# A change to a kernel

A Trainium2 kernel in raw Bass. Each change is traced through the code before it is run; then its result is given, and at the end why.

## The inputs

The reference program's inputs, by name, type and shape:

~~~text
x: float32 [3125, 256]
src: int32 [100000]
dst: int32 [100000]
edge_attr_3: float32 [100000, 3]
edge_attr_4: float32 [100000, 4]
edge_attr_8: float32 [100000, 8]
edge_weight: float32 [100000]
L0_gnn_W6: float32 [256, 256]
L0_gnn_b6: float32 [256]
L0_gnn_W7: float32 [256, 256]
L0_gnn_b7: float32 [256]
L0_gnn_Wp: float32 [256, 256]
L0_gnn_bp: float32 [256]
L1_gnn_w1_s: float32 [64, 64]
L1_gnn_w1_v: float32 [64, 64]
L1_gnn_wsc_s: float32 [64, 64]
L1_gnn_wsc_v: float32 [64, 64]
L1_gnn_w2_s: float32 [128, 64]
L1_gnn_w2_v: float32 [128, 64]
L1_gnn_fc_w1: float32 [8, 64]
L1_gnn_fc_w2: float32 [64, 64]
L1_gnn_fc_w3: float32 [64, 256]
L1_gnn_g_s: float32 [64]
L1_gnn_g_v: float32 [64]
L2_gnn_W: float32 [256, 256]
L2_gnn_a_src: float32 [8, 32]
L2_gnn_a_dst: float32 [8, 32]
L2_gnn_edge_W: float32 [256, 3]
L2_gnn_edge_b: float32 [256]
L2_gnn_bias: float32 [256]
L3_gnn_W: float32 [256, 256]
L3_gnn_b: float32 [256]
~~~

## The kernel

This version passes the check below. Parts that the changes do not touch are left out, as marked.

~~~python
from contextlib import ExitStack
import numpy as np
import concourse.bass as bass
from concourse import mybir
F32, I32, BF16 = mybir.dt.float32, mybir.dt.int32, mybir.dt.bfloat16
ALU, ACT, AX = mybir.AluOpType, mybir.ActivationFunctionType, mybir.AxisListType
def up(n, m):
    return -(-n // m) * m
P = 128
N, E, D = 3125, 100000, 256
NB = -(-N // P)
NPAD = NB * P
LAST = N - (NB - 1) * P
BJ = 16
EJ = up(-(-E // P), BJ)
EF = E - (P - 1) * EJ
PADS = EJ - EF
H, HD = 8, 32
MUL = 64
NCD = up((E + (P - 1) * NB) // P, 8)
GS = 2
NUS = up((E + (GS * P - 1) * NB) // (GS * P), 16)
NCS = NUS * GS
RD, RS = 8, 16
D_IDX, D_DL, D_W, D_EA, D_ONE, D_DST = 0, 1, 2, 3, 6, 7
NO_DST = 4095.0
S_IDX, S_SL, S_SH, S_EA = 0, 1, 2, 6
TW = D + H
BIG = float(2.0 ** 100)
# ... lines 30 to 33 left out
    def n(self, k):
        return self.base + k
# ... lines 36 to 40 left out
    def s(self, c, ring):
        return self.sems[c % ring]
    def n(self, c, ring):
        return self.base[c % ring] + 16 * (c // ring + 1)
# ... lines 45 to 47 left out
class Numbers:
    def __init__(self, eng, regs, row, top):
        self.eng, self.regs, self.row, self.top, self.first = eng, regs, row, top, None
    def at(self, i):
# ... lines 52 to 54 left out
        return self.eng.snap(self.regs[i % 16], min_val=0, max_val=self.top)
def program(nc, t, out):
    with ExitStack() as ctx:
        v, a, pe, g, sp = nc.vector, nc.scalar, nc.tensor, nc.gpsimd, nc.sync
# ... lines 59 to 63 left out
        def again(old, count):
            new = Signal(old.s)
            new.over(old.base + count)
            return new
# ... lines 68 to 73 left out
        ps = [ctx.enter_context(nc.psum_tensor(f"bank{i}", [P, 512], F32))[:, :] for i in range(8)]
        rec_d_dram, rec_s_dram = dram("rec_d", (P * NCD + PADS, RD)), dram("rec_s", (P * NCS + PADS, RS))
        key_dram = dram("key_dram", (EJ, P))
# ... lines 77 to 80 left out
        weights_dram = dram("weights_dram", (NCS, P, D))
        din_dram = dram("din_dram", (NB, P))
        ew_dram = dram("ew_dram", (4, D))
        JD, JS = up(NCD, P) // P, up(NUS, P) // P
        blk_d_dram, blk_s_dram = dram("blk_d_dram", (P, JD), I32), dram("blk_s_dram", (P, JS), I32)
        dl_dram, ea_dram = dram("dl_dram", (NCD, P), BF16), dram("ea_dram", (9, NCD, P), BF16)
        ident, iota = sb("ident", P), sb("iota", P)
        lane = sb("lane", 1)
        rec_d = sb("rec_d_sb", NCD * RD)
        big = sb("big", NCS * RS)
        acc = sb("acc", 2 * NCD * H)
        x = sb("x_res", NB * D)
        norm = sb("norm", max(NCD, NCS))
        idx_s, sl_s = sb("idx_s", NCS, I32), sb("sl_s", NCS)
# ... lines 95 to 110 left out
        def lanes(col, n, k):
            return col.rearrange("p (n o) -> p n o", o=1).to_broadcast([col.shape[0], n, k])
        def rows(row, n, k):
            return row.rearrange("p (o k) -> p o k", o=1).to_broadcast([row.shape[0], n, k])
        def two(name):
            return t[name].rearrange("(k p) n -> p k n", p=P)
        def everywhere(name, n):
            return t[name].rearrange("(o n) -> o n", o=1).to_broadcast([P, n])
        def by_rank(table):
            rows_in = table.shape[0] - PADS
            return table[0:rows_in].rearrange("(p c) r -> p (c r)", p=P)
# ... lines 122 to 142 left out
        NBATCH = EJ // BJ
# ... lines 144 to 151 left out
        ranked_hot, step_done, prefix_kept = (again(blocks_hot, 2 * NBATCH), again(blocks_counted, NBATCH),
                                                signal("prefix_kept"))
        lanes_turned, lanes_hot = signal("lanes_turned"), signal("lanes_hot")
        picks_done, bcast_used = signal("picks_done"), again(blocks_summed, NBATCH)
        rows_ready, fields_staged = signal("rows_ready"), signal("fields_staged")
        bcast_in = slots("bcast_in", 2)
        numbers_ready, numbers_out, numbers_in = signal("numbers_ready"), signal("numbers_out"), signal("numbers_in")
        scattered_s, scattered_d, deg_kept = signal("scattered_s"), signal("scattered_d"), signal("degrees_kept")
# ... lines 160 to 174 left out
        snap = [take((BJ + 1) * NB).rearrange("p (j k) -> p j k", j=BJ + 1) for _ in range(2)]
        hot_b = [h.rearrange("p j k -> p (j k)") for h in hot_hi]
        behind = snap[0][:, 0:BJ, :].rearrange("p j k -> p (j k)")
# ... lines 178 to 188 left out
        cnt_lo = [[r.bitcast(BF16).rearrange("p (j k) -> p j k", j=BJ) for r in half[0:2]]
                  for half in (cnt_first, cnt_second)]
        cnt_w = [[r.bitcast(BF16).rearrange("p (j s k) -> p j s k", j=BJ, s=4) for r in half[2:4]]
                 for half in (cnt_first, cnt_second)]
        stage_s = acc[:, 0:EJ * RS].rearrange("p (j r) -> p j r", r=RS)
        stage_d = x[:, 0:EJ * RD].rearrange("p (j r) -> p j r", r=RD)
        bcast = [cut(ring, k * BJ * P, BJ * P, BJ, P) for k in range(2)]
# ... lines 196 to 202 left out
        earlier = ring[:, o:o + 4 * BJ]
# ... lines 204 to 213 left out
        HT = BJ // 2
        lane_hot = [[cut(wts, k * HT * P, HT * P, HT, P) for k in range(2)],
                    [r.rearrange("p (j e) -> p j e", j=HT) for r in cnt_first[0:2]]]
        left = wts[:, 0:EJ]
        o = 2 * HT * P
        ident_b, ones_b, at_or_behind = (wts[:, o + k * P // 2:o + (k + 1) * P // 2].bitcast(BF16) for k in range(3))
        base = wts[:, o + 3 * P // 2:o + 3 * P // 2 + NB]
        hot_bank = [ps[bank].bitcast(BF16) for bank in (1, 7)]
        key_bank, pick_bank = [ps[1], ps[6]], [ps[4], ps[6]]
        iota_p, lower_p = ps[5][:, 0:P], ps[5][:, P:2 * P]
        counts = [ps[6][:, 0:4 * NB], ps[0][:, 0:4 * NB]]
        ones, before = small[:, 0:P], small[:, P:2 * P]
        o = 2 * P
        nodes, start = small[:, o:o + NB], small[:, o + NB:o + 2 * NB]
        o += 2 * NB
# ... lines 229 to 233 left out
        pad_s, pad_d = sl_s[:, 0:NCS], norm[:, 0:NCD]
        counted = ring[:, 0:JD * NB]
        number_s, number_d = deg_d[:, 0:JS], deg_d[:, JS:JS + JD]
# ... lines 237 to 242 stand in the diff
            g.iota(lane, [[0, 1]], base=0, channel_multiplier=1,
                   allow_small_or_imprecise_dtypes=True).then_inc(made.s, 1)
            g.memset(pad_s, 0.0).then_inc(made.s, 1)
            g.memset(pad_d, 0.0).then_inc(made.s, 1)
            g.wait_ge(made.s, 4)
            g.memset(pad_s.rearrange("p (c r) -> p c r", r=RS)[:, :, S_SL], -1.0).then_inc(made.s, 1)
# ... lines 249 to 255 left out
            for k, (stage, table, landed) in enumerate(((stage_s, rec_s_dram, scattered_s),
                                                        (stage_d, rec_d_dram, scattered_d))):
                g.wait_ge(fields_staged.s, k + 1)
                for j in range(EJ):
                    if k == 0 and j % EH == 0:
                        g.wait_ge(attrs_staged.s, 4 * (j // EH + 1))
                    if j % BJ == 0:
                        g.wait_ge(rows_ready.s, k * NBATCH + j // BJ + 1)
# ... lines 264 to 278 left out
        def prepare_sync():
# ... lines 280 to 286 left out
            sp.dma_start(rec_s_dram[0:P * NCS].rearrange("(p n c) r -> p n (c r)", p=P, n=RS),
                         rows(pad_s, RS, NCS)).then_inc(prefilled.s, 16)
# ... lines 289 to 293 left out
                    load_lanes(buf.rearrange("p j k -> p (j k)"), name, part * EH, EH, attrs_in)
            sp.wait_ge(key_kept.s, 1)
            sp.dma_start(key_dram[0:6 * P].rearrange("(g j) p -> j g p", g=6),
# ... lines 297 to 308 stand in the diff
                sp.dma_start(table, buf).then_inc(numbers_out.s, 16)
                sp.wait_ge(numbers_out.s, 16 * (n + 1))
                sp.dma_start(row[0:1, 0:length], table.rearrange("(o p) j -> o (p j)", o=1)).then_inc(numbers_in.s, 16)
        def prepare_scalar():
# ... lines 313 to 315 left out
            for part in range(QUARTERS):
                js = slice(part * EH, (part + 1) * EH)
                landed += 16 * 3 * (3 if part * EH < EF else 2)
                a.wait_ge(attrs_in.s, landed)
                a.copy(stage_s[:, js, S_SH:S_SH + 4], ea4_raw).then_inc(attrs_staged.s, 1)
                a.copy(stage_s[:, js, S_EA:S_EA + 8], ea8_raw).then_inc(attrs_staged.s, 1)
                a.copy(stage_d[:, js, D_EA:D_EA + 3], ea3_raw).then_inc(attrs_staged.s, 1)
# ... lines 323 to 333 stand in the diff
                pe.matmul(ps[0][:, 0:BJ * NB], ones_b, hot_b[b % 2],
                          start=(b == 0), stop=(b == NBATCH - 1)).then_inc(blocks_counted.s, 1)
        def places_tensor(b):
            pe.wait_ge(blocks_hot.s, NBATCH + b + 1)
            if b >= 2:
                pe.wait_ge(rows_ready.s, b - 1)
# ... lines 340 to 342 left out
        def count_tensor(b):
            for k in range(2):
                pe.wait_ge(counted_hot.s, 2 * b + k + 1)
                for q in range(BJ):
                    ins = pe.matmul(counts[k], cnt_lo[b % 2][k][:, q, :],
                                    cnt_w[b % 2][k][:, q].rearrange("p s k -> p (s k)"),
                                    start=(b == 0 and q == 0), stop=(b == NBATCH - 1 and q == BJ - 1))
# ... lines 350 to 355 left out
        def rank_tensor(b):
            nk = BJ + 1
            pe.wait_ge(ranked_hot.s, ranked_hot.n(b + 1))
# ... lines 359 to 365 stand in the diff
                pe.matmul(bank[:, (q + 1) * NB:nk * NB].rearrange("p (j k) -> p j k", j=BJ - q),
                          hot_lo[b % 2][:, q, :], rows(hot_hi[b % 4][:, q, :], BJ - q, NB),
                          start=False, stop=(q == BJ - 1))
            if b >= 1:
                pe.wait_ge(lanes_hot.s, b)
            for half in range(2):
                for q in range(HT):
                    ins = pe.transpose(hot_bank[half][:, q * P:(q + 1) * P], hot_lo[b % 2][:, half * HT + q, :],
                                       ident_b)
            ins.then_inc(step_done.s, 1)
        def pick_tensor(b):
            pe.wait_ge(prefix_kept.s, b + 1)
            pe.wait_ge(lanes_hot.s, b + 1)
            pe.wait_ge(rows_ready.s, NBATCH + max(0, b - 1))
            for q in range(BJ):
                ins = pe.matmul(pick_bank[b % 2][:, q * NB:(q + 1) * NB], lane_hot[b % 2][q // HT][:, q % HT, :],
                                snap[b % 2][:, q, :], start=True, stop=True)
            return ins
        def prepare_tensor():
            pe.wait_ge(consts.s, 2)
            blocks_tensor()
            pe.wait_ge(keys_ready.s, 1)
            for q in range(7):
                width = min(P, EJ - q * P)
                ins = pe.transpose(key_bank[q // 4][0:width, (q % 4) * P:(q % 4 + 1) * P],
                                   key_f[:, q * P:q * P + width], ident)
            ins.then_inc(key_turned.s, 1)
            for b in range(NBATCH + 2):
                if b < NBATCH:
# ... lines 395 to 397 left out
                if b >= 2:
                    ins = count_tensor(b - 2)
                    if b - 2 in (NBATCH - 3, NBATCH - 1):
                        ins.then_inc(counted_used.s, 1)
            start_tensor()
            pe.wait_ge(rows_ready.s, NBATCH)
            for b in range(NBATCH + 1):
                if b < NBATCH:
# ... lines 406 to 412 stand in the diff
        def blocks_vector(b, pass_i):
            at_b = pass_i * NBATCH + b
# ... lines 415 to 421 left out
        def block_starts_vector():
            v.wait_ge(blocks_counted.s, NBATCH)
            drained(v.tensor_reduce(units, ps[0][:, 0:BJ * NB].rearrange("p (k j) -> p k j", k=NB), AX.X, ALU.add))
            unit_starts(GS * P, units, ends_s)
            drained(v.tensor_scalar(base, firsts, float(GS * P), None, ALU.mult))
        def block_places_vector(b):
            js = slice(b * BJ, (b + 1) * BJ)
# ... lines 429 to 435 left out
            table_rows(0, js, b, NCS)
        def count_vector(k, b):
            js, hi = slice(b * BJ, (b + 1) * BJ), hot_hi[2 + k]
            v.tensor_tensor(cnt_lo[b % 2][k], rows(iota_p, BJ, P), lanes(key_lo[k][:, js], BJ, P), ALU.is_equal)
            drained(v.tensor_tensor(hi, rows(iota_p[:, 0:NB], BJ, NB), lanes(key_hi[k][:, js], BJ, NB), ALU.is_equal))
            v.tensor_tensor(cnt_w[b % 2][k], hi.rearrange("p j (o k) -> p j o k", o=1).to_broadcast([P, BJ, 4, NB]),
                            w_part[:, :, js].rearrange("p s (j o) -> p j s o", o=1).to_broadcast([P, BJ, 4, NB]),
# ... lines 443 to 447 left out
        def unit_starts(unit, counted_edges, ends):
            drained(v.tensor_scalar(units_i, counted_edges, float(unit - 1), None, ALU.add))
            drained(v.tensor_scalar(units_i, units_i, unit.bit_length() - 1, None, ALU.logical_shift_right))
            drained(v.tensor_copy(units, units_i))
            drained(v.tensor_tensor_scan(ends, units, zeros.to_broadcast([P, NB]), 0.0, ALU.add, ALU.add))
            drained(v.tensor_tensor(firsts, ends, units, ALU.subtract))
        def start_vector():
# ... lines 455 to 458 left out
            drained(v.tensor_scalar(start, firsts, float(P), None, ALU.mult))
            v.tensor_tensor(start, start, ps[0][:, 4 * NB:5 * NB], ALU.add).then_inc(start_ready.s, 1)
        def rank_vector(b):
            js = slice(b * BJ, (b + 1) * BJ)
            if b >= 2:
                v.wait_ge(step_done.s, step_done.n(b - 1))
# ... lines 465 to 467 left out
            v.wait_ge(bcast_in.s(b, 2), bcast_in.n(b, 2))
            for q in range(BJ):
                at_q = (b % 4) * BJ + q
                ins = v.scalar_tensor_tensor(out=bcast[b % 2][:, q, :], in0=bcast[b % 2][:, q, :],
                                             scalar=key_f[:, b * BJ + q:b * BJ + q + 1], in1=lower_p,
                                             op0=ALU.is_equal, op1=ALU.mult, accum_out=earlier[:, at_q:at_q + 1])
            ins.then_inc(bcast_used.s, 1)
        def rows_vector(b):
            v.drain()
            v.wait_ge(step_done.s, step_done.n(min(b + 3, NBATCH + 1)))
            drained(v.tensor_tensor(picked_rows, hot_hi[b % 4],
                                   pick_bank[b % 2][:, 0:BJ * NB].rearrange("p (j k) -> p j k", j=BJ), ALU.mult))
            drained(v.tensor_reduce(place, picked_rows, AX.X, ALU.add))
            drained(v.tensor_tensor(place, place, earlier[:, (b % 4) * BJ:(b % 4 + 1) * BJ], ALU.add))
            table_rows(1, slice(b * BJ, (b + 1) * BJ), b, NCD)
        def table_rows(k, js, b, chunks):
            drained(v.tensor_copy(place_i, place))
# ... lines 485 to 489 left out
            if padded < BJ:
                n = BJ - padded
                drained(v.tensor_scalar(place[:, 0:n], iota[:, 0:n], float(P * chunks + b * BJ + padded - EF), pad_lane,
                                       ALU.add, ALU.mult))
                drained(v.tensor_tensor(place_hi[:, padded:BJ], place_hi[:, padded:BJ], place[:, 0:n], ALU.add))
            v.scalar_tensor_tensor(out=row_of[k][:, js], in0=place_lo, scalar=float(chunks), in1=place_hi,
                                   op0=ALU.mult, op1=ALU.add).then_inc(rows_ready.s, 1)
        def bucket_numbers(nb, j, number, ends, out_i):
# ... lines 498 to 500 left out
            return v.tensor_scalar(out_i[:, 0:j], bucket_of[:, 0:j], float(nb - 1), None, ALU.min)
# ... lines 502 to 517 left out
        def prepare_vector():
# ... lines 519 to 528 left out
            v.tensor_scalar(ident, iota, lane[:, 0:1], None, ALU.is_equal)
            v.tensor_scalar(before, iota, lane[:, 0:1], None, ALU.is_gt)
            v.tensor_scalar(at_or_behind, iota, lane[:, 0:1], -1.0, ALU.is_le, ALU.mult)
            v.tensor_scalar(pad_lane, lane, float(P - 1), None, ALU.is_equal)
# ... lines 533 to 538 left out
            for b in range(NBATCH):
# ... lines 540 to 550 left out
            for q in range(7):
                width = min(P, EJ - q * P)
                ins = v.tensor_copy(turned_key[0:width, q * P:(q + 1) * P],
                                    key_bank[q // 4][0:width, (q % 4) * P:(q % 4 + 1) * P])
            ins.then_inc(key_kept.s, 1)
            for b in range(NBATCH + 2):
                if b < NBATCH:
                    blocks_vector(b, 1)
                if 1 <= b <= NBATCH:
# ... lines 560 to 562 left out
                if b == NBATCH + 1:
# ... lines 564 to 566 left out
                        count_vector(k, b - 2)
            v.wait_ge(counted_used.s, 2)
            degrees_vector(0, deg_s)
            degrees_vector(1, deg_d_first)
            start_vector()
# ... lines 572 to 577 stand in the diff
            bucket_numbers(NB, JS, number_s, ends_s, bucket_i).then_inc(numbers_ready.s, 1)
            v.drain()
            bucket_numbers(NB, JD, number_d, ends_d, block_i).then_inc(numbers_ready.s, 1)
            v.drain()
            v.tensor_copy(deg_d, deg_d_first)
            v.drain().then_inc(deg_kept.s, 1)
        o = 0
        rec_b = cut(acc, o, 3 * P, 3, P)
        o += 3 * P
        rec_t = cut(acc, o, 2 * P, 2, P)
        o += 2 * P
        h1 = cut(acc, o, 2 * 512, 2, 512)
        o += 2 * 512
        h2 = cut(acc, o, 2 * 512, 2, 512)
        o += 2 * 512
        RW = 16
        w_out = cut(acc, o, RW * D, RW, D)
        o += RW * D
        fc1 = cut(acc, o, 512, 4, P)
        o += 512
        fc2, fc3 = acc[:, o:o + P], acc[:, o + P:o + P + D]
# ... lines 599 to 602 left out
        fc_zeroed, fc_in, fc_scaled = signal("fc_zeroed"), signal("fc_in"), signal("fc_scaled")
        rec_b_in, w_stored = slots("rec_b_in", 3), slots("w_stored", 2)
        rec_turned, rec_kept = signal("rec_turned"), signal("rec_kept")
        first_done, first_act = signal("first_done"), signal("first_act")
        second_done, second_act = signal("second_done"), signal("second_act")
# ... lines 608 to 614 stand in the diff
            v.wait_ge(fc_in.s, 16 * 18)
# ... lines 616 to 624 stand in the diff
                sp.dma_start(fc1[k * RS + S_EA:k * RS + S_EA + 8, k // 2, (k % 2) * MUL:(k % 2) * MUL + MUL],
                             t["L1_gnn_fc_w1"]).then_inc(fc_in.s, 16)
            for k in range(2):
                sp.dma_start(fc2[k * MUL:(k + 1) * MUL, k * MUL:(k + 1) * MUL],
                             t["L1_gnn_fc_w2"]).then_inc(fc_in.s, 16)
# ... lines 630 to 738 stand in the diff
        v.wait_ge(numbers_in.s, 32)
        meet()
# ... lines 741 to 777 left out
        def linear_tensor(view, weight, width=D):
            for n in range(NB + 2):
                if n < NB:
                    if n >= 4:
                        pe.wait_ge(col_kept.s, col_kept.n(n - 3))
                    for k in range(2):
                        ins = pe.transpose(ps[n % 4][:, k * P:(k + 1) * P], view[:, n, k * P:(k + 1) * P], ident)
# ... lines 785 to 794 left out
        def linear_keep(b):
# ... lines 796 to 798 left out
            a.copy(turned[:, b % 4, :], ps[b % 4][:, 0:D]).then_inc(col_kept.s, 1)
# ... lines 800 to 827 left out
        NT = up(NCD, P) // P
# ... lines 829 to 836 left out
        def rows_tensor():
            pe.wait_ge(rec_in.s, 16)
            for f, where in enumerate(row_fields):
                for g_i in range(NT):
                    c0 = last_chunk(g_i)
                    ins = pe.transpose(ps[2 * f + g_i // 4][:, g_i % 4 * P:(g_i % 4 + 1) * P],
                                       recd3[:, c0:c0 + P, where], ident)
                ins.then_inc(rows_turned.s, 1)
        def rows_vector_parts():
            for f in range(4):
# ... lines 847 to 851 left out
                for lo, hi, bank in halves:
                    ins = v.tensor_copy(part[:, 0, lo:hi], bank[:, 0:hi - lo])
                then_v(ins)
                if f < 3:
                    for lo, hi, bank in halves:
                        ins = v.tensor_tensor(row_left[:, lo:hi], bank[:, 0:hi - lo], part[:, 0, lo:hi], ALU.subtract)
# ... lines 858 to 873 left out
        def first_sync():
# ... lines 875 to 880 left out
            sp.dma_start(rec_d, by_rank(rec_d_dram)).then_inc(rec_in.s, 16)
# ... lines 882 to 950 left out
        def first_scalar():
            for n in range(NCD + 12):
# ... lines 953 to 959 left out
                if c >= 0:
# ... lines 961 to 966 left out
                    ins = a.mul(onehot[:, c % 16, :], dst_hot[c // 8 % 4][:, c % 8, :], norm[:, c:c + 1])
# ... lines 968 to 1052 left out
        def second_sync():
            sp.wait_ge(table_out.s, table_out.n(0))
            sp.dma_start(big[:, 0:NCS * RS], by_rank(rec_s_dram)).then_inc(rec_in.s, 16)
# ... lines 1056 to 1122 left out
        def y_scalar():
            for b in range(NB):
# ... lines 1125 to 1127 left out
                a.copy(turned1[0:MUL, b % 2, :], ps[b % 2][0:MUL, :]).then_inc(col_kept.s, 1)
# ... lines 1129 to 1167 left out
        def third_sync():
# ... lines 1169 to 1175 left out
            for c in range(NCS):
                if c >= W1:
                    sp.wait_ge(mixed.s, c - W1 + 1)
                sp.dma_start(w_rows[:, c % W1, :], weights_dram[c]).then_inc(w_rows_in.s(c, W1), 16)
# ... lines 1180 to 1199 left out
        def third_scalar():
            a.wait_ge(keys_kept.s, 1)
            for n in range(NCS + 7):
# ... lines 1203 to 1213 left out
                if 0 <= c < NCS:
# ... lines 1215 to 1218 left out
                    if c % 4 == 3:
                        then_a(ins)
                        a.activation(hot, hot, ACT.Relu, bias=1.0, scale=-1.0).then_inc(hot_made.s, 1)
# ... lines 1222 to 1301 left out
        def output_scalar():
            root_scalar(dn)
            for n in range(NB + 2):
                if n < NB:
# ... lines 1306 to 1309 left out
                    a.copy(turned_x[0:MUL, n % 2, :], ps[4 * (n % 2) + 1][0:MUL, :]).then_inc(col_kept.s, 1)
# ... lines 1311 to 1413 left out
        def attention_scalar():
            for n in range(NB + 3):
# ... lines 1416 to 1418 left out
                if b >= 0:
                    a.wait_ge(col_product.s, col_product.n(b + 1))
                    a.copy(source[:, b, :], ps[4 + b % 4][:, 0:TW])
                    a.copy(heads[:, b, 0, :], ps[4 + b % 4][:, H:LW2]).then_inc(source_kept.s, 1)
            a.drain().then_inc(table_ready.s, 1)
            a.wait_ge(ends_spread.s, ends_spread.n(1))
            for k, buf in enumerate((first_bc, last_bc)):
                for half in range(2):
                    a.copy(buf[:, half * CH:(half + 1) * CH], ps[2 * k + half][:, 0:CH]).then_inc(ends_kept.s, 1)
        def attention_vector():
# ... lines 1429 to 1461 left out
            for j in range(3):
                rows_j = slice(j * 32, j * 32 + 32)
# ... lines 1464 to 1469 left out
        def attention_constants_vector():
            v.tensor_reduce(ones_row, ident[:, 9:9 + 3 * 32].rearrange("p (j k) -> p j k", j=3)[:, :, 0], AX.X, ALU.add)
# ... lines 1472 to 1493 left out
            then_v(v.tensor_reduce(hmask, ident.rearrange("p (c h) -> p h c", h=H), AX.X, ALU.add))
            v.tensor_reduce(cmask, ident.rearrange("p (c h) -> p c h", h=H), AX.X, ALU.add)
# ... lines 1496 to 1508 left out
        both = cut(ring, o, 2 * P, 2, P)
# ... lines 1510 to 1521 left out
        hots_made, heads_done, enc_done = again(mixed, NCS), again(dotted, NCS), again(reduced, NCS)
        made_heads, added_logits = again(scaled_y, NCS), again(mids_v, NUS)
        logits_kept, logits_turned, turns_made = again(rec_turned, NG), again(rec_kept, NG), again(first_done, NG)
        turns_kept, maxed, max_turned = again(first_act, NG), again(second_done, NG), again(second_act, NG)
        picked_ends, max_kept = again(third_done, NCS), again(w_kept, NCS)
        nodes_spread, enc_kept = again(rows_ready, 2 * NBATCH), again(hot_made, 0)
# ... lines 1528 to 1536 left out
        def logits_sync():
            for n in range(-16, NCD):
                if n % 16 == 0:
                    i = n // 16 + 1
                    if i < NBT:
# ... lines 1542 to 1544 left out
                        sp.dma_start(hot_n[:, i % 3, 0:nc_i * P], dl_dram[16 * i:16 * i + nc_i]
                                     .rearrange("(o c) e -> o (c e)", o=1).to_broadcast([P, nc_i * P])
# ... lines 1547 to 1567 left out
        def logits_tensor():
            blk = Numbers(pe, regs_t, blk_d_row, NB - 1)
            pe.wait_ge(consts_made.s, consts_made.n(1))
            for n in range(NCD + 24):
# ... lines 1572 to 1597 left out
                for i in range(NBT):
                    end = min(16 * i + 15, NCD - 1)
                    parts = in_batch(i) * H
                    if n == end + 4:
# ... lines 1602 to 1604 left out
                        pe.transpose(ps[5][0:parts, 0:P], alpha[:, 16 * i:16 * i + parts // H, :]
                                     .rearrange("p c h -> p (c h)"), ident).then_inc(logits_turned.s, 1)
                    if n == end + 12:
# ... lines 1608 to 1610 left out
                        pe.transpose(ps[7][:, 0:parts], both[0:parts, i % 2, :], ident[0:parts, 0:parts])
# ... lines 1612 to 1614 left out
        def logits_scalar():
            a.wait_ge(consts_made.s, consts_made.n(1))
            for n in range(NCD + 16):
# ... lines 1618 to 1623 left out
                for i in range(NBT):
# ... lines 1625 to 1627 left out
                    if n == 16 * i:
                        if i >= 1:
                            a.wait_ge(turns_made.s, turns_made.n(i))
                        a.copy(node_of[:, 0:parts].rearrange("p (c h) -> p c h", h=H),
                               lanes(dst[:, 16 * i:16 * i + chunks], chunks, H)).then_inc(nodes_spread.s, 1)
                    if n == min(16 * i + 6, NCD + 1):
# ... lines 1634 to 1636 left out
                        a.copy(turns[0:parts, i % 2, 0:P], ps[6][0:parts, 0:P]).then_inc(turns_kept.s, 1)
                    if n == end + 11:
# ... lines 1639 to 1641 left out
                        a.mul(picks[0:parts, 0, :], cmask[0:parts, :], both[0:parts, i % 2, 0:1])
                        a.mul(picks[0:parts, 1, :], cmask[0:parts, :], both[0:parts, i % 2, P - 1:P]
                              ).then_inc(picked_ends.s, 1)
                    if n == end + 15:
                        a.wait_ge(max_turned.s, max_turned.n(i + 1))
                        a.copy(amax[:, 16 * i:16 * i + chunks, :].rearrange("p c h -> p (c h)"), ps[7][:, 0:parts])
                        a.copy(bwd[:, 16 * i:16 * i + chunks], ps[7][0:H, P:P + chunks])
                        a.copy(fwd[:, 16 * i:16 * i + chunks], ps[7][0:H, P + 16:P + 16 + chunks]
# ... lines 1650 to 1722 left out
        ident_b3 = ring[:, o:o + P // 2].bitcast(BF16)
        assert o + P // 2 <= ring.shape[1]
        accs_zeroed, carried, carry_spread = again(lanes_turned, 0), again(lanes_hot, NBATCH), again(picks_done, 0)
        carry_used, lowered = again(counted_used, 2), again(counted_hot, 2 * NBATCH)
        aways_made = again(mids_g, NUS)
        exps, msgs_v = again(step_done, NBATCH + 1), again(prefix_kept, NBATCH)
        def sums_sync():
            for c in range(NCD):
                if c >= RB:
                    sp.wait_ge(msgs_v.s, msgs_v.n(c - RB + 1))
                sp.dma_start(hs[:, c % RB, :], rows_spill[c]).then_inc(spill.s(c, RB), 16)
        def weighted_rows(eng, c):
            eng.wait_ge(exps.s, exps.n(c // 4 + 1))
# ... lines 1736 to 1744 left out
        def sums_scalar():
            a.copy(ident_b3, ident)
            a.copy(away_b[:, 0, :], off_first).then_inc(aways_made.s, 1)
            for n in range(NCD + 6):
                if n < NCD and n % 4 == 0:
# ... lines 1750 to 1752 left out
                    for k in range(4):
                        ins = a.activation(hot[:, k, :], iota, ACT.Abs, bias=recd3[:, n + k, D_DL:D_DL + 1], scale=-1.0)
                    then_a(ins)
                    a.activation(hot, hot, ACT.Relu, bias=1.0, scale=-1.0).then_inc(hot_made.s, 1)
                c = n - 6
                if c >= 0 and c % 4 == 3:
# ... lines 1759 to 1762 left out
                    a.activation(msg[:, 4 * (i % 2):4 * (i % 2) + 4, D:TW], alpha[:, 4 * i:4 * i + 4, :],
                                 ACT.Exp).then_inc(exps.s, 1)
        def away_tensor(k):
            cs = slice(k // (2 * H) * CH, (k // (2 * H) + 1) * CH)
            pe.matmul(ps[k % 8][:, 0:CH], ident_b3, away_b[:, k % 2, cs], start=True, stop=False)
        def sums_tensor():
# ... lines 1769 to 1772 left out
            for k in range(4 * H):
                half, h, reach = k // (2 * H), k // 2 % H, (fwd, bwd)[k % 2]
# ... lines 1775 to 1777 left out
                pe.matmul(ps[k % 8][:, 0:CH], lanes(ident[0:H, h:h + 1], 1, P)[:, 0, :],
                          reach[:, half * CH:(half + 1) * CH], start=False, stop=True).then_inc(carry_spread.s, 1)
            pe.wait_ge(carry_used.s, carry_used.n(4 * H))
            pe.wait_ge(accs_zeroed.s, accs_zeroed.n(1))
            for c in range(NCD):
                pe.wait_ge(hot_made.s, hot_made.n(c // 4 + 1))
                pe.wait_ge(msgs_v.s, msgs_v.n(c + 1))
# ... lines 1785 to 1788 left out
        def carry_vector():
# ... lines 1790 to 1797 left out
            for half in range(2):
                cs = slice(half * CH, (half + 1) * CH)
# ... lines 1800 to 1807 left out
        def sums_vector():
            blk = Numbers(v, regs_v, blk_d_row, NB - 1)
            v.wait_ge(accs_zeroed.s, accs_zeroed.n(1))
            for n in range(NCD + 4):
                c = n
                if c < NCD:
                    weighted_rows(v, c).then_inc(msgs_v.s, 1)
# ... lines 1815 to 1865 left out
        def fourth_vector():
            blk = Numbers(v, regs_v, blk_s_row, NB - 1)
            for n in range(NCS + 16):
                if n < NCS:
# ... lines 1870 to 1881 left out
        def fourth_tensor():
            for c in range(NCS):
# ... lines 1884 to 1920 left out
        gather_pool(sg, scaled_table, lambda c: idx_s[:, c:c + 1], NCS, R4)
# ... lines 1922 to 1935 left out
def kernel(**inputs):
# ... lines 1937 to 1940 left out
    for name in _INS:
        arr = np.ascontiguousarray(inputs[name])
# ... lines 1943 to 1948 left out
~~~

## The check

Each version is built for the chip and then run in the instruction-level simulator with its race detector on. The run must end, and the outputs must be finite and agree with the reference within bounds. A version can fail by a data race, a semaphore race, a deadlock, NaN or inf, wrong values, a read of memory that it has not written, or a refusal by the build. The simulator fills memory that was never written with NaN and refuses most reads of bytes that still belong to an earlier tile.

## Change 1, to the kernel above

~~~diff
--- before.py
+++ after.py
@@ -237,6 +237,14 @@
         bucket_of, bucket_i = ring[:, 1000:1000 + JD], ring[:, 1100:1100 + JD].bitcast(I32)
         block_i = ring[:, 1200:1200 + JD].bitcast(I32)
         DIN = 9600
+        NG = NCS // 8
+        FIRST = 12
+        STEPS = up(8 * NG + 14, NBATCH - FIRST) // (NBATCH - FIRST)
+        third_bank = [ps[0][:, 0:D], ps[5][:, D:2 * D]]
+        turn_bank = ps[0][:, D:D + P]
+        hidden_bank = ps[3]
+        def mlp_steps(b):
+            return range(max(0, (b - FIRST) * STEPS), max(0, min(8 * NG + 14, (b - FIRST + 1) * STEPS)))
         def prepare_pool():
             g.iota(iota, [[1, P]], base=0, channel_multiplier=0,
                    allow_small_or_imprecise_dtypes=True).then_inc(made.s, 1)
@@ -297,12 +305,21 @@
                          turned_key[:, 0:6 * P].rearrange("j (g p) -> j g p", g=6)).then_inc(key_out.s, 16)
             sp.dma_start(key_dram[6 * P:EJ], turned_key[0:EJ - 6 * P, 6 * P:7 * P]).then_inc(key_out.s, 16)
             sp.wait_ge(key_out.s, 32)
-            for b in range(NBATCH):
-                if b >= 2:
-                    sp.wait_ge(bcast_used.s, bcast_used.n(b - 1))
-                sp.dma_start(bcast[b % 2].rearrange("p j e -> p (j e)"),
-                             key_dram[b * BJ:(b + 1) * BJ].rearrange("(o j) p -> o (j p)", o=1)
-                             .to_broadcast([P, BJ * P])).then_inc(bcast_in.s(b, 2), 16)
+            for b in range(-1, NBATCH + 1):
+                if b + 1 < NBATCH:
+                    if b >= 1:
+                        sp.wait_ge(bcast_used.s, bcast_used.n(b))
+                    sp.dma_start(bcast[(b + 1) % 2].rearrange("p j e -> p (j e)"),
+                                 key_dram[(b + 1) * BJ:(b + 2) * BJ].rearrange("(o j) p -> o (j p)", o=1)
+                                 .to_broadcast([P, BJ * P])).then_inc(bcast_in.s(b + 1, 2), 16)
+                if b == FIRST:
+                    fc_sync()
+                for n in range(3, NG + 3):
+                    if 8 * n - 2 in mlp_steps(b):
+                        mlp_sync(n)
+            for n in range(3, NG + 3):
+                if 8 * n - 2 >= 8 * NG + 14:
+                    mlp_sync(n)
             kept = ((bucket_i[:, 0:JS], blk_s_dram, blk_s_row, P * JS), (block_i, blk_d_dram, blk_d_row, P * JD))
             for n, (buf, table, row, length) in enumerate(kept):
                 sp.wait_ge(numbers_ready.s, n + 1)
@@ -323,11 +340,15 @@
                 a.copy(stage_d[:, js, D_W], w_raw[:, js]).then_inc(attrs_staged.s, 1)
             for b in range(NBATCH):
                 a.wait_ge(step_done.s, step_done.n(b + 1))
-                a.copy(snap[b % 2].rearrange("p j k -> p (j k)"), ps[2 + b % 2][:, 0:(BJ + 1) * NB]
+                a.copy(snap[b % 2].rearrange("p j k -> p (j k)"), ps[2][:, 0:(BJ + 1) * NB]
                        ).then_inc(prefix_kept.s, 1)
                 for half in range(2):
                     ins = a.copy(lane_hot[b % 2][half].rearrange("p j e -> p (j e)"), hot_bank[half])
                 ins.then_inc(lanes_hot.s, 1)
+                for n in mlp_steps(b):
+                    mlp_scalar(n)
+            for n in mlp_steps(NBATCH):
+                mlp_scalar(n)
         def blocks_tensor():
             for b in range(NBATCH):
                 pe.wait_ge(blocks_hot.s, b + 1)
@@ -359,7 +380,7 @@
             if b >= 1:
                 pe.wait_ge(prefix_kept.s, b)
             carry = start if b == 0 else snap[(b - 1) % 2][:, BJ, :]
-            bank = ps[2 + b % 2]
+            bank = ps[2]
             pe.matmul(bank[:, 0:nk * NB].rearrange("p (j k) -> p j k", j=nk), ident, rows(carry, nk, NB),
                       start=True, stop=False)
             for q in range(BJ):
@@ -406,7 +427,12 @@
                     rank_tensor(b)
                 if b >= 1:
                     ins = pick_tensor(b - 1)
-            ins.then_inc(step_done.s, 1)
+                if b == NBATCH:
+                    ins.then_inc(step_done.s, 1)
+                if b == FIRST:
+                    pe.wait_ge(fc_scaled.s, 1)
+                for n in mlp_steps(b):
+                    mlp_tensor(n)
         def field(out_f, key, shift, mask):
             drained(v.tensor_scalar(tmp_i, key, shift, mask, ALU.logical_shift_right, ALU.bitwise_and))
             drained(v.tensor_copy(out_f, tmp_i))
@@ -572,6 +598,8 @@
             for b in range(NBATCH + 3):
                 if b < NBATCH:
                     rank_vector(b)
+                if b == FIRST:
+                    mlp_vector()
                 if b >= 3:
                     rows_vector(b - 3)
             v.wait_ge(number_made.s, 2)
@@ -608,7 +636,6 @@
         third_done, w_kept = signal("third_done"), signal("w_kept")
         din_turned, din_ready = signal("din_turned"), signal("din_ready")
         din_out, din_in = signal("din_out"), signal("din_in")
-        NG = NCS // 8
         def mlp_vector():
             v.wait_ge(scattered_s.s, 16 * EJ)
             v.memset(fc_all, 0.0).then_inc(fc_zeroed.s, 1)
@@ -616,9 +643,10 @@
             then_v(v.tensor_scalar(fc3, fc3, 0.125, None, ALU.mult))
             v.tensor_scalar(fc3[:, 2 * MUL:3 * MUL], fc3[:, 2 * MUL:3 * MUL], 0.5773502691896258, None,
                             ALU.mult).then_inc(fc_scaled.s, 1)
+        def degrees_out_vector():
             v.wait_ge(din_turned.s, 1)
             v.tensor_copy(din_t, ps[4][0:NB, 0:P]).then_inc(din_ready.s, 1)
-        def mlp_sync():
+        def fc_sync():
             sp.wait_ge(scattered_s.s, 16 * EJ)
             sp.wait_ge(fc_zeroed.s, 1)
             for k in range(8):
@@ -630,109 +658,103 @@
                 for to, part in enumerate((0, 2, 3, 1)):
                     sp.dma_start(fc3[k * MUL:(k + 1) * MUL, to * MUL:(to + 1) * MUL],
                                  t["L1_gnn_fc_w3"][:, part * MUL:(part + 1) * MUL]).then_inc(fc_in.s, 16)
-            for n in range(NG + 2):
-                if n < NG:
-                    if n >= 3:
-                        sp.wait_ge(rec_turned.s, n - 2)
-                        sp.wait_ge(w_kept.s, 8 * (n - 2))
-                    sp.dma_start(rec_b[:, n % 3, :], by_rank(rec_s_dram)[:, n * P:(n + 1) * P]
-                                 ).then_inc(rec_b_in.s(n, 3), 16)
-                i = n - 2
-                if i >= 0:
-                    sp.wait_ge(w_kept.s, 8 * (i + 1))
-                    sp.dma_start(weights_dram[8 * i:8 * i + 8].rearrange("c p k -> p c k"),
-                                 w_out[:, 8 * (i % 2):8 * (i % 2) + 8, :]).then_inc(w_stored.s(i, 2), 16)
+            for n in range(3):
+                rec_b_sync(n)
+        def rec_b_sync(n):
+            sp.dma_start(rec_b[:, n % 3, :], by_rank(rec_s_dram)[:, n * P:(n + 1) * P]
+                         ).then_inc(rec_b_in.s(n, 3), 16)
+        def mlp_sync(n):
+            i = n - 3
+            sp.wait_ge(w_kept.s, 8 * (i + 1))
+            sp.dma_start(weights_dram[8 * i:8 * i + 8].rearrange("c p k -> p c k"),
+                         w_out[:, 8 * (i % 2):8 * (i % 2) + 8, :]).then_inc(w_stored.s(i, 2), 16)
+            if n < NG:
+                sp.wait_ge(rec_turned.s, n - 2)
+                rec_b_sync(n)
+        def degrees_sync():
             sp.wait_ge(din_ready.s, 1)
             sp.dma_start(din_dram, din_t).then_inc(din_out.s, 16)
             sp.wait_ge(din_out.s, 16)
             sp.dma_start(din_row, din_dram.rearrange("(o b) p -> o (b p)", o=1).to_broadcast([P, NPAD])
                          ).then_inc(din_in.s, 16)
-        def mlp_tensor():
+        def mlp_tensor(n):
+            c = n - 5
+            if c >= 0 and c % 8 == 0 and c // 8 < NG:
+                i = c // 8
+                pe.wait_ge(rec_b_in.s(i, 3), rec_b_in.n(i, 3))
+                if i >= 1:
+                    pe.wait_ge(rec_kept.s, i)
+                pe.transpose(turn_bank, rec_b[:, i % 3, :], ident).then_inc(rec_turned.s, 1)
+            c = n - 7
+            if c >= 0 and c % 8 == 0 and c // 8 < NG:
+                i = c // 8
+                pe.wait_ge(rec_kept.s, i + 1)
+                if i >= 1:
+                    pe.wait_ge(second_act.s, i)
+                for j in range(4):
+                    ins = pe.matmul(hidden_bank[:, j * P:(j + 1) * P], fc1[:, j, :], rec_t[:, i % 2, :],
+                                    start=True, stop=True)
+                ins.then_inc(first_done.s, 1)
+            c = n - 10
+            if c >= 0 and c % 8 == 0 and c // 8 < NG:
+                i = c // 8
+                pe.wait_ge(first_act.s, i + 1)
+                pe.matmul(hidden_bank, fc2, h1[:, i % 2, :], start=True, stop=True).then_inc(second_done.s, 1)
+            c = n - 14
+            if 0 <= c < NCS:
+                i, k = c // 8, c % 8
+                half = slice((k % 2) * MUL, (k % 2) * MUL + MUL)
+                if k == 0:
+                    pe.wait_ge(second_act.s, i + 1)
+                if c >= 2:
+                    pe.wait_ge(w_kept.s, c - 1)
+                pe.matmul(third_bank[c % 2], h2[half, i % 2, (k // 2) * P:(k // 2) * P + P],
+                          fc3[half, :], start=True, stop=True).then_inc(third_done.s, 1)
+        def degrees_tensor():
             pe.wait_ge(deg_kept.s, 1)
-            pe.wait_ge(fc_scaled.s, 1)
-            for n in range(8 * NG + 14):
-                i = n // 8
-                c = n - 5
-                if c >= 0 and c % 8 == 0 and c // 8 < NG:
-                    i = c // 8
-                    pe.wait_ge(rec_b_in.s(i, 3), rec_b_in.n(i, 3))
-                    if i >= 1:
-                        pe.wait_ge(rec_kept.s, i)
-                    pe.transpose(ps[0][:, 0:P], rec_b[:, i % 3, :], ident).then_inc(rec_turned.s, 1)
-                c = n - 7
-                if c >= 0 and c % 8 == 0 and c // 8 < NG:
-                    i = c // 8
-                    pe.wait_ge(rec_kept.s, i + 1)
-                    if i >= 1:
-                        pe.wait_ge(first_act.s, i)
-                    for j in range(4):
-                        ins = pe.matmul(ps[1][:, j * P:(j + 1) * P], fc1[:, j, :], rec_t[:, i % 2, :],
-                                        start=True, stop=True)
-                    ins.then_inc(first_done.s, 1)
-                c = n - 10
-                if c >= 0 and c % 8 == 0 and c // 8 < NG:
-                    i = c // 8
-                    pe.wait_ge(first_act.s, i + 1)
-                    if i >= 1:
-                        pe.wait_ge(second_act.s, i)
-                    pe.matmul(ps[4], fc2, h1[:, i % 2, :], start=True, stop=True).then_inc(second_done.s, 1)
-                c = n - 14
-                if 0 <= c < NCS:
-                    i, k = c // 8, c % 8
-                    half = slice((k % 2) * MUL, (k % 2) * MUL + MUL)
-                    if k == 0:
-                        pe.wait_ge(second_act.s, i + 1)
-                    if c >= 3:
-                        pe.wait_ge(w_kept.s, c - 2)
-                    pe.matmul(ps[5 + c % 3][:, 0:D], h2[half, i % 2, (k // 2) * P:(k // 2) * P + P],
-                              fc3[half, :], start=True, stop=True).then_inc(third_done.s, 1)
-            pe.wait_ge(deg_kept.s, 1)
-            pe.wait_ge(second_act.s, NG)
             pe.transpose(ps[4][0:NB, 0:P], deg_d[:, 0:NB], ident).then_inc(din_turned.s, 1)
-        def mlp_scalar():
-            for n in range(8 * NG + 14):
-                c = n - 5
-                if c >= 0 and c % 8 == 0 and c // 8 < NG:
-                    i = c // 8
-                    a.wait_ge(rec_turned.s, i + 1)
+        def mlp_scalar(n):
+            c = n - 5
+            if c >= 0 and c % 8 == 0 and c // 8 < NG:
+                i = c // 8
+                a.wait_ge(rec_turned.s, i + 1)
+                if i >= 2:
+                    a.wait_ge(first_done.s, i - 1)
+                a.copy(rec_t[:, i % 2, :], turn_bank).then_inc(rec_kept.s, 1)
+            c = n - 7
+            if c >= 0 and c % 8 == 0 and c // 8 < NG:
+                i = c // 8
+                a.wait_ge(first_done.s, i + 1)
+                if i >= 2:
+                    a.wait_ge(second_done.s, i - 1)
+                a.activation(h1[:, i % 2, :], hidden_bank, ACT.Silu, scale=float(1.0 / np.sqrt(8.0))
+                             ).then_inc(first_act.s, 1)
+            c = n - 10
+            if c >= 0 and c % 8 == 0 and c // 8 < NG:
+                i = c // 8
+                a.wait_ge(second_done.s, i + 1)
+                if i >= 2:
+                    a.wait_ge(third_done.s, 8 * (i - 1))
+                a.activation(h2[:, i % 2, :], hidden_bank, ACT.Silu, scale=0.125).then_inc(second_act.s, 1)
+            c = n - 14
+            if 0 <= c < NCS:
+                i, k = c // 8, c % 8
+                a.wait_ge(third_done.s, c + 1)
+                if k == 0:
+                    a.wait_ge(rec_b_in.s(i, 3), rec_b_in.n(i, 3))
                     if i >= 2:
-                        a.wait_ge(first_done.s, i - 1)
-                    a.copy(rec_t[:, i % 2, :], ps[0][:, 0:P]).then_inc(rec_kept.s, 1)
-                c = n - 7
-                if c >= 0 and c % 8 == 0 and c // 8 < NG:
-                    i = c // 8
-                    a.wait_ge(first_done.s, i + 1)
-                    if i >= 2:
-                        a.wait_ge(second_done.s, i - 1)
-                    a.activation(h1[:, i % 2, :], ps[1], ACT.Silu, scale=float(1.0 / np.sqrt(8.0))
-                                 ).then_inc(first_act.s, 1)
-                c = n - 10
-                if c >= 0 and c % 8 == 0 and c // 8 < NG:
-                    i = c // 8
-                    a.wait_ge(second_done.s, i + 1)
-                    if i >= 2:
-                        a.wait_ge(third_done.s, 8 * (i - 1))
-                    a.activation(h2[:, i % 2, :], ps[4], ACT.Silu, scale=0.125).then_inc(second_act.s, 1)
-                c = n - 14
-                if 0 <= c < NCS:
-                    i, k = c // 8, c % 8
-                    a.wait_ge(third_done.s, c + 1)
-                    if k == 0:
-                        a.wait_ge(rec_b_in.s(i, 3), rec_b_in.n(i, 3))
-                        if i >= 2:
-                            a.wait_ge(w_stored.s(i, 2), w_stored.n(i, 2) - 16)
-                    a.mul(w_out[:, c % RW, 0:2 * MUL], ps[5 + c % 3][:, 0:2 * MUL],
-                          rec_b[:, i % 3, k * RS + S_SH:k * RS + S_SH + 1])
-                    a.copy(w_out[:, c % RW, 2 * MUL:D], ps[5 + c % 3][:, 2 * MUL:D]).then_inc(w_kept.s, 1)
+                        a.wait_ge(w_stored.s(i, 2), w_stored.n(i, 2) - 16)
+                a.mul(w_out[:, c % RW, 0:2 * MUL], third_bank[c % 2][:, 0:2 * MUL],
+                      rec_b[:, i % 3, k * RS + S_SH:k * RS + S_SH + 1])
+                a.copy(w_out[:, c % RW, 2 * MUL:D], third_bank[c % 2][:, 2 * MUL:D]).then_inc(w_kept.s, 1)
         prepare_pool()
         prepare_sync()
         prepare_scalar()
         prepare_tensor()
         prepare_vector()
-        mlp_vector()
-        mlp_sync()
-        mlp_tensor()
-        mlp_scalar()
+        degrees_out_vector()
+        degrees_sync()
+        degrees_tensor()
         v.wait_ge(w_stored.s(NG - 2, 2), w_stored.n(NG - 2, 2))
         v.wait_ge(w_stored.s(NG - 1, 2), w_stored.n(NG - 1, 2))
         v.wait_ge(scattered_d.s, 16 * EJ)
~~~

### Trace

1. Hunks in order.
- Constants: NG moved up, FIRST=12, STEPS, `third_bank` (ps[0] cols 0:256, ps[5] cols 256:512), `turn_bank` (ps[0] cols 256:384), `hidden_bank` (ps[3]), `mlp_steps`.
- `prepare_sync`: bcast loads shifted by one trip; `fc_sync` and `mlp_sync` interleaved.
- `prepare_scalar`: prefix read from ps[2] only; `mlp_scalar(n)` steps added.
- `rank_tensor`: ps[2] only. `prepare_tensor`: final step_done moved inside the loop, fc_scaled wait, `mlp_tensor(n)` steps.
- `prepare_vector`: `mlp_vector` at b=12. The degree transpose is split into `degrees_*`.
- MLP bodies: per-step functions, with ps[3] shared by layers one and two and a third-layer ring of two.

2. Numbers. NB=25, EJ=784, NBATCH=49, NCD=808, NUS=416, NCS=832, NG=104. There are 8*104+14=846 steps, and up(846,37)=851, so STEPS=23. `mlp_steps(12)`=0..22, `mlp_steps(13)`=23..45, `mlp_steps(48)`=828..845. b<12 and b=49 give empty ranges. Every step is issued once.

3. Bcast loads. With m=b+1, load m waits `bcast_used.n(m-1)` for m>=2, the old condition. At b=12 load 13 goes out first, after rank_vector(11) has released slot 1. Closed.

4. Can vector, sync and PE lock at b=12? Vector runs rank_vector(12), then waits scattered_s. The Pool scatter with k=0 needs pass-0 rows and staged attributes, all produced before ranking on the printed lines. Sync has passed its bcast_used wait of 12 and enters `fc_sync`, which needs only scattered_s and fc_zeroed. The DMAs number 8+2+8=18, matching `16 * 18`. PE pick_tensor(11) waits rows_ready 49+10, which rows_vector(9) supplies after `mlp_vector`; rows_vector(9) needs step_done.n(12), from rank_tensor(11), already issued. No cycle.

5. Sync later. `mlp_sync(n)` waits w_kept 8(n-2), produced at scalar step 8(n-3)+21=8n-3, just before its tag 8n-2. n=3 has tag 22 in batch 12. n=105 has tag 838 in batch 48. n=106 has tag 846, in no batch, and the tail loop takes it. A middle trip, n=53: tag 422, batch 12+18=30; it needs scalar step 421, also batch 30. Load 31 is already issued, so rank 30 and its successor are not starved. All 104 stores are issued. Load n reuses slot n%3 only after rec_turned n-2 and w_kept 8(n-2), so both readers of record n-3 are finished. The slot semaphores are observed by PE and scalar before the next increment. Closed.

6. PE against scalar. In each batch PE does rank b, pick b-1, mlp b; scalar does prefix b, lanes b, mlp b. rank_tensor(b+1) waits prefix_kept b+1, incremented before mlp_scalar of batch b. That wait also makes the single ps[2] bank safe: rank b cannot start before scalar has copied prefix b-1. Scalar's w_stored wait for group i needs store i-2, tag 8i+6, before scalar step 8i+14. No cycle.

7. step_done. PE still increments once per rank and once at b=49, 50 in total, which serves `min(b + 3, NBATCH + 1)`. Closed.

8. ps[3]. First layer i waits second_act i (the read of i-1 is done). Second layer i waits first_act i+1. Both overwrites follow the scalar read. h1 is guarded by second_done i-1, h2 by third_done 8(i-1), rec_t by first_done i-1. Closed.

9. SBUF overlays. rec_b, h1, w_out and fc1 lie in acc, under stage_s = acc[:, 0:12544]. `fc_sync` and `mlp_vector` both wait scattered_s 16*EJ. Do ranking buffers also lie there? Some of their definitions are left out. Before the change, ranking had no printed wait for scattered_s, so placing them under live stage_s would have clashed already. Nothing printed shows an overlap.

10. The degree transpose into ps[4] waits only deg_kept. Vector signals that after rows_vector(48), its last read of pick_bank[0]=ps[4]. The removed second_act wait protected the second layer, now in ps[3]. Closed.

11. ps[5]. `iota_p, lower_p = ps[5][:, 0:P], ps[5][:, P:2 * P]` are in cols 0:256; odd chunks write cols 256:512. Bytes are disjoint. Is the bank? 512 fp32 make one 2 KiB bank, so it is the same bank, on all four quadrants. rank_vector(b) reads `in1=lower_p` 16 times per batch. Example: PE in batch 13 (steps 23..45) issues chunk c=9 at step 23, waiting only w_kept 8. Vector may then be in rank_vector(14), which waits step_done.n(13), incremented by rank_tensor(12), and bcast_in(14), loaded at sync b=13 once bcast_used is 13. Neither side waits for the other. Scalar's mul and copy out of `third_bank[1]` are likewise unordered with vector's reads. The Trainium skill's PSUM page says two engines on one bank × quadrant at once raise PSUM_COLLISION even at disjoint columns, and wants guards by bank.

12. ps[0]. At step 8i+5 PE transposes into cols 256:384, waiting rec_b_in and rec_kept i. For i=2, step 21, the last even chunk issued is c=6 at step 20, whose own wait was w_kept 5. Scalar may still be reading chunk 6 from ps[0] cols 0:256. In return, chunk 8 at step 22 waits w_kept 7, met by chunk 6, which scalar reads before its turn_bank copy; so PE may write ps[0] during that copy. This is a second unordered bank pair. Byte ranges and written bits are harmless: every matmul here is start and stop, and a clear leaves data in place.

13. The third-layer ring by bytes: chunk c waits w_kept c-1, so chunk c-2 is kept. Closed.

14. Weighing. Deadlock, counts, DRAM order and byte overlap all close. What remains is engines sharing ps[5] and ps[0] with no order by bank. ps[5] ranks first, because vector reads it in every rank batch beside PE writes. Whether it is reported depends on the race detector treating a bank as the unit; the check names a PSUM bank conflict among data races. The forecast is a data race on ps[5] or ps[0]; if the detector compares only bytes, the version should pass.

Verdict before the run: it fails with a data race (chance of passing: 42 in 100).

### Result

The version failed with a data race.

~~~text
PsumBankConflict: PSUM bank conflict (core 0): PE WRITE(bank0) and the earlier Activation READ(bank0) both use PSUM bank 0, partitions 0-31, and nothing orders them: the earlier instruction is Activation instruction #59 and engine PE is only synchronized with Activation instructions through #58.
Prior Instruction I-5539 : ACT TensorCopy wait:S[rec_turned]>=2 out=[dt.float32@acc_set+512:[[12928, 128], [1, 128]]] in=[dt.float32@bank0_set+256:[[512, 128], [1, 128]]]  update:S[rec_kept]++1
Current Instruction I-11989 :  PE Matmult wait:S[second_act]>=1 out=[dt.float32@bank0_set:[[512, 128], [1, 256]]] in=[dt.float32@acc_set+7424:[[12928, 64], [1, 256]], dt.float32@acc_set+1664:[[12928, 64], [1, 128]]] start_tensor_calc=True stop_tensor_calc=True tile_size=(64, 128) tile_position=(0, 0)  update:S[third_done]++1
~~~

## Trying a fix

Step 12 found it: PE's Matmult into bank0, columns 0:256, waits `second_act`>=1 (Activation #58) and misses #59, the `turn_bank` copy. A repair must order each bank: the transpose joins serialized `ps[3]`; all chunks share `ps[0]`, waiting `w_kept` c. This also mends step 11's `ps[5]`.

~~~diff
--- before.py
+++ after.py
@@ -241,6 +241,6 @@
         FIRST = 12
         STEPS = up(8 * NG + 14, NBATCH - FIRST) // (NBATCH - FIRST)
-        third_bank = [ps[0][:, 0:D], ps[5][:, D:2 * D]]
-        turn_bank = ps[0][:, D:D + P]
+        third_bank = [ps[0][:, 0:D], ps[0][:, D:2 * D]]
+        turn_bank = ps[3][:, 0:P]
         hidden_bank = ps[3]
         def mlp_steps(b):
@@ -684,5 +684,5 @@
                 pe.wait_ge(rec_b_in.s(i, 3), rec_b_in.n(i, 3))
                 if i >= 1:
-                    pe.wait_ge(rec_kept.s, i)
+                    pe.wait_ge(second_act.s, i)
                 pe.transpose(turn_bank, rec_b[:, i % 3, :], ident).then_inc(rec_turned.s, 1)
             c = n - 7
@@ -707,6 +707,6 @@
                 if k == 0:
                     pe.wait_ge(second_act.s, i + 1)
-                if c >= 2:
-                    pe.wait_ge(w_kept.s, c - 1)
+                if c >= 1:
+                    pe.wait_ge(w_kept.s, c)
                 pe.matmul(third_bank[c % 2], h2[half, i % 2, (k // 2) * P:(k // 2) * P + P],
                           fc3[half, :], start=True, stop=True).then_inc(third_done.s, 1)
~~~

In `ps[3]` transpose i follows the second activation of i-1, layer one follows `rec_kept` i+1, and layer two follows `first_act` i+1. In `ps[0]` each chunk follows the previous keep; `ps[5]` is left to the ranking. Transpose step 8i+5 needs scalar step 8i+2, and chunk step n needs n-1, so no cycle arises. The remaining risk is an overlay in left-out lines, hidden by the first stop. Chance of passing: 80 in 100.

The patched version passed the check.

The pass confirms that ordering the MLP's accesses in `ps[0]` and `ps[3]` removes the reported conflict; the patched version was not run on a chip. The patch cures the fault. It gives up the third-layer ring of two: chunk c now waits for the keep of chunk c-1. It also frees `ps[5]` for the ranking's reads, but no run tested that move, or any hunk, alone.

## Why change 1 failed

The deciding rule is that two engines may not share a PSUM bank × quadrant without an order between them, even at disjoint columns. The message reports it and the Trainium skill's PSUM page states it. Before the change the turn used `ps[0]` and the third layer used `ps[5 + c % 3]`. A chip would be harmed if the accesses overlap in time: that page gives `PSUM_COLLISION` and wrong read data.

The trace in hindsight. The forecast was right, and step 12 decided it. Its example, chunk 8 against the copy of record 2, holds; the reported pair is an earlier one of the same kind.

Step 14 is false in "ps[5] ranks first": the conflict reported is in bank 0, and PE issues chunk 0 at MLP step 14, before the first `ps[5]` chunk at MLP step 15. Step 14 is also false in "the check names a PSUM bank conflict among data races": the check as printed names only a data race, and it is the result that shows a bank conflict counted as one. The result also settles its doubt "if the detector compares only bytes": the detector goes by bank.

Step 11's `ps[5]` pair is real in the printed code, though not reported. The patched version lacks it, since its third layer uses only `ps[0]`. Step 9 rested on left-out definitions.

To carry over. When PSUM regions of interleaved stages are packed into one bank, check every engine's access, reads included, against every other engine's access to that bank × quadrant, disjoint columns included, and find the wait that orders each pair, starting with the first trip where a ring has no reuse wait yet.
